# A change to a kernel

A Trainium2 kernel in Tile for eight cores. Each change is traced through the code before it is run; then its result is given, and at the end why.

## The inputs

From the reference program:

~~~python
kernel_name = 'mk_seq_preln_d1_jaxref_r2_9c740d'
~~~

The reference program's inputs, by name, type and shape, before any split over the cores:

~~~text
L0_attn_x: bfloat16 [8, 1024, 512]
L0_attn_W_DQ: bfloat16 [512, 128]
L0_attn_W_UQ: bfloat16 [128, 512]
L0_attn_W_QR: bfloat16 [128, 256]
L0_attn_W_DKV: bfloat16 [512, 128]
L0_attn_W_UK: bfloat16 [128, 512]
L0_attn_W_UV: bfloat16 [128, 512]
L0_attn_W_KR: bfloat16 [512, 16]
L0_attn_W_O: bfloat16 [512, 512]
L0_ffn_w_gate: bfloat16 [1408, 512]
L0_ffn_w_up: bfloat16 [1408, 512]
L0_ffn_w_down: bfloat16 [512, 1408]
~~~

## The kernel

This version passes the check below. Parts that the changes do not touch are left out, as marked.

~~~python
import ml_dtypes
import numpy as np
from concourse import mybir
BF = mybir.dt.bfloat16
F32 = mybir.dt.float32
U16 = mybir.dt.uint16
U32 = mybir.dt.uint32
ALU = mybir.AluOpType
ACTF = mybir.ActivationFunctionType
AX = mybir.AxisListType
CORES = ("core_a", "core_b", "hbm")
S, D, H, DH, DR = 1024, 512, 16, 32, 16
SCALE = 1.0 / float(np.sqrt(np.float32(48.0)))
C80 = 80.0 * SCALE
def input_shard_spec():
    return {
        "L0_attn_x": (CORES, None, None),
        "L0_ffn_w_gate": ("hbm", ("core_a", "core_b")),
        "L0_ffn_w_up": ("hbm", ("core_a", "core_b")),
        "L0_ffn_w_down": (CORES, None),
    }
def _tables():
# ... lines 23 to 27 left out
    tq = np.concatenate([np.ones((32, S), np.float32), cs] * 2, 0)
# ... lines 29 to 34 left out
    onehot = np.zeros((4, 128, 32), np.float32)
# ... lines 36 to 44 left out
    bfc[:, 128:256] = np.tile(selk, (4, 1))
    bfc[:, 256:384] = onehot.transpose(1, 0, 2).reshape(128, 128)
    bfc[:, 384:896] = sel.transpose(1, 0, 2).reshape(128, 512)
    return tq, np.tile(cs, (4, 1)), bfc.astype(ml_dtypes.bfloat16)
class Buf:
    def __init__(self, gr, tag):
        self.gr, self.tag, self.tile, self.ops, self.first = gr, tag, None, [], None
    def __call__(self, dtype=None):
        t = self.tile
        return t if dtype is None else t[:].bitcast(dtype)
class Op:
    __slots__ = ("eng", "dur", "fn", "deps", "p", "acq", "bufs", "end", "n", "start", "lab")
class Graph:
    CROSS, SAME = 0.2, {"P": 0.0, "A": 0.12, "D": 0.13, "G": 0.1, "S": 0.0}
    def __init__(self):
        self.lab = ""
        self.ops, self.wr, self.rd, self.tags, self.late, self.marks = [], {}, {}, {}, {}, {}
    def buf(self, tag):
        return Buf(self, tag)
    def mark(self, name):
        return self.marks.setdefault(name, ("mark", name))
    def op(self, eng, dur, fn, r=(), w=(), p=0.0):
        o = Op()
        o.eng, o.dur, o.fn, o.p, o.acq, o.bufs, o.end, o.n, o.lab = eng, dur, fn, p, [], set(), None, len(self.ops), self.lab
        deps = set()
        for k in r:
            deps.update(self.wr.get(k, ()))
        for k in w:
            deps.update(self.wr.get(k, ()))
            deps.update(self.rd.get(k, ()))
        for k in r:
            self.rd.setdefault(k, []).append(o)
        for k in w:
            self.wr[k] = [o]
            self.rd[k] = []
        for k in list(r) + list(w):
            b = k if isinstance(k, Buf) else k[0]
            if isinstance(b, Buf) and b not in o.bufs:
                o.bufs.add(b)
                b.ops.append(o)
                if b.first is None:
                    b.first = o
                    o.acq.append(b)
        o.deps = [d for d in deps if d is not o]
        self.ops.append(o)
        return o
    def schedule(self):
        left = set(self.ops)
        free = {e: 0.0 for e in "PADGS"}
        hist = {}
        first_of = {}
        out = []
        cands = {e: [o for o in self.ops if o.eng == e] for e in "PADGS"}
        while left:
            best = None
            for e in "PADGS":
                eb = None
                for o in cands[e]:
                    t = free[e]
                    ok = True
                    for d in o.deps:
                        if d.end is None:
                            ok = False
                            break
                        t = max(t, d.end + (self.SAME[e] if d.eng == e else self.CROSS))
                    if not ok:
                        continue
                    for b in o.acq:
                        n = self.tags[b.tag][3]
                        h = hist.setdefault(b.tag, [])
                        same = sum(1 for x in o.acq if x.tag == b.tag)
                        k = len(h) + o.acq.index(b) % same if same > 1 else len(h)
                        if k >= n:
                            old = h[k - n]
                            for d in old.ops:
                                if d.end is None:
                                    ok = False
                                    break
                                t = max(t, d.end + self.CROSS)
                        if not ok:
                            break
                    if not ok:
                        continue
                    if eb is None or (t < eb[0] - 0.02) or (t <= eb[0] + 0.02 and o.p < eb[1].p):
                        eb = (t, o)
                if eb is not None and (best is None or eb[0] < best[0]):
                    best = eb
            assert best is not None, "no op can run"
            t, o = best
            o.start, o.end = t, t + o.dur
            free[o.eng] = o.end if o.eng != "S" else free["S"]
            for b in o.acq:
                hist.setdefault(b.tag, []).append(b)
            left.remove(o)
            cands[o.eng].remove(o)
            out.append(o)
        self.span = max(o.end for o in out)
        return out
    def show(self):
        for e in "PADG":
            b = [0.0] * 40
            for o in self.ops:
                if o.eng == e:
                    x = o.start
                    while x < o.end:
                        k = int(x // 10)
                        y = min(o.end, 10 * k + 10)
                        b[k] += y - x
                        x = y + 1e-9
            print("PREDICTED", e, " ".join(f"{10 * v:3.0f}" for v in b[:int(self.span // 10) + 1]))
    def emit(self, o):
        for b in o.acq:
            pool, shape, dt, n = self.tags[b.tag]
            pool = pool or self.late[b.tag][0]
            b.tile = pool.tile(shape, dt, name=b.tag + str(o.n), tag=b.tag)
        o.fn()
def kernel(tc, ins, outs):
    nc = tc.nc
    out = outs[0]
    V, SC, G, PE = nc.vector, nc.scalar, nc.gpsimd, nc.tensor
# ... lines 165 to 169 left out
    with contextlib.ExitStack() as st:
        pool = lambda name, bufs: st.enter_context(tc.sbuf_pool(name=name, bufs=bufs))
        pp = lambda name, bufs: st.enter_context(tc.psum_pool(name=name, bufs=bufs))
        cst = pool("cst", 1)
        pools = {n: pool(f"r{n}", n) for n in (1, 2, 3, 6)}
        ps_s = pp("ps_s", 2)
        ps_o = pp("ps_o", 1)
        ps_u = pp("ps_u", 1)
        ps_a = pp("ps_a", 2)
        wq1_cm = tc.sbuf_pool(name="wq1", bufs=1)
        wq1 = wq1_cm.__enter__()
        xt = cst.tile([128, 8, 512], BF, name="xt")
        xv = ins["L0_attn_x"][:, :, :].rearrange("o (t p) d -> p (o t) d", p=128)
        nc.sync.dma_start(out=xt[:, 0:2, :], in_=xv[:, 0:2, :])
        wdq = cst.tile([128, 4, 128], BF, name="wdq")
        wdkv = cst.tile([128, 4, 128], BF, name="wdkv")
        wkr0 = cst.tile([128, 4, 16], BF, name="wkr0")
        wuq0 = cst.tile([128, 512], BF, name="wuq0")
        wqr0 = cst.tile([128, 256], BF, name="wqr0")
        wuk0 = cst.tile([128, 512], BF, name="wuk0")
        wuv = cst.tile([128, 512], BF, name="wuv")
        wo = cst.tile([128, 4, 512], BF, name="wo")
        tq = cst.tile([128, S], F32, name="tq")
        cst32 = cst.tile([128, S], F32, name="cst32")
        bfc = cst.tile([128, 896], BF, name="bfc")
# ... lines 195 to 205 left out
        wn = wq1.tile([128, 2112], BF, name="wn")
# ... lines 207 to 217 left out
        onehot = lambda g: bfc[:, 256 + 32 * g:288 + 32 * g]
        sel = lambda g: bfc[:, 384 + 128 * g:512 + 128 * g]
        mhalf = cst.tile([128, 2], F32, name="mhalf")
        V.memset(mhalf[:], -0.5)
        wkr = cst.tile([128, 4, 32], BF, name="wkr")
        wqp = cst.tile([128, 16, 64], BF, name="wqp")
        wkp = cst.tile([128, 16, 64], BF, name="wkp")
        G.memset(wkp[:], 0.0)
        kT = cst.tile([128, 8, S], BF, name="kT")
        vS = cst.tile([128, 8, 512], BF, name="vS")
        mine = wq1.tile([128, 2112], BF, name="mine")
        wq = wq1.tile([128, 2112], BF, name="wq")
        allw = cst.tile([128, 8, 2112], BF, name="allw")
        opened = []
        gr = Graph()
        op = gr.op
        TAGS = {
            "s": (ps_s, [128, 2, 512], F32, 2), "o": (ps_o, [128, 256], F32, 1), "u": (ps_u, [128, 256], F32, 1),
            "ab": (ps_a, [128, 512], F32, 2),
            "pb": (pools[6], [128, 2, 512], BF, 6),
        }
        for n, shape, dt, k in (
                ("xn", [128, 512], BF, 2), ("xnT", [128, 4, 256], BF, 2), ("cT", [128, 512], BF, 2), ("krp", [128, 256], BF, 2),
                ("qb", [128, 512], BF, 2), ("qT", [128, 8, 256], BF, 2), ("osb", [128, 4, 256], BF, 3), ("usb", [128, 256], F32, 1),
                ("rec", [128, 256], BF, 3), ("oT", [128, 4, 256], BF, 2), ("x2", [128, 512], F32, 3), ("ob", [128, 512], BF, 2),
                ("xq", [128, 512], BF, 3), ("xqT", [128, 4, 128], BF, 3), ("h", [128, 1408], BF, 3), ("hT", [128, 11, 128], BF, 2),
                ("th", [128, 352], BF, 2), ("us", [128, 352], BF, 2), ("vx", [128, 512], BF, 2), ("mx", [128, 512], BF, 2),
                ("vh", [128, 704], BF, 3), ("mh", [128, 704], BF, 3), ("am", [128, 44], F32, 3), ("sc", [128, 44], BF, 3),
                ("ri", [128, 44], BF, 3)):
            TAGS[n] = (pools[k], shape, dt, k)
        gr.tags = TAGS
        TAGS["ev"] = (None, [128, 8, 512], BF, 2)
        gr.late["ev"] = opened
        B = gr.buf
        pe = lambda cols: cols / 1950.0
        dv = lambda n, x=1: 0.065 + n / (960.0 * x)
        ac = lambda n: 0.05 + n * 0.000833
        def setup_weights(p):
            KR, QP, KP = gr.mark("wkr"), gr.mark("wqp"), gr.mark("wkp")
            def swap_pairs(dst, src, w, p):
                d = dst.rearrange("p h (i t) -> p h i t", t=2)
                s = src.rearrange("p h (i t) -> p h i t", t=2)
                op("G", 0.4, lambda: G.tensor_scalar_mul(out=d[:, :, :, 0], in0=s[:, :, :, 1], scalar1=-1.0), w=[w], p=p)
                op("G", 0.2, lambda: G.tensor_copy(out=d[:, :, :, 1], in_=s[:, :, :, 0]), w=[w], p=p)
            op("G", 0.2, lambda: G.tensor_copy(out=wkr[:, :, 0:16], in_=wkr0[:]), r=[gr.mark("wload")], w=[KR], p=p)
            swap_pairs(wkr[:, :, 16:32], wkr0[:], KR, p)
            op("G", 0.6, lambda: G.tensor_copy(out=wqp[:, :, 0:32], in_=wuq0[:].rearrange("p (h d) -> p h d", d=32)),
               r=[gr.mark("wload")], w=[QP], p=p)
            qr0 = wqr0[:].rearrange("p (h d) -> p h d", d=16)
            op("G", 0.35, lambda: G.tensor_copy(out=wqp[:, :, 32:48], in_=qr0), w=[QP], p=p)
            swap_pairs(wqp[:, :, 48:64], qr0, QP, p)
            op("G", 0.6, lambda: G.tensor_copy(out=wkp[:, :, 0:32], in_=wuk0[:].rearrange("p (h d) -> p h d", d=32)), w=[KP], p=p)
        def layernorm(src, dst, rd, p):
            st6, mv, ve, rs = B("st6"), B("mv"), B("ve"), B("rs")
            op("D", 0.6, lambda: V.bn_stats(out=st6()[:], in_=src()), r=rd, w=[st6], p=p)
            op("D", 0.08, lambda: V.bn_aggr(out=mv()[:], in_=st6()[:]), r=[st6], w=[mv], p=p)
            op("D", 0.07, lambda: V.tensor_scalar_add(out=ve()[:], in0=mv()[:, 1:2], scalar1=1e-5), r=[mv], w=[ve], p=p)
            op("G", 0.6, lambda: G.tensor_tensor(out=rs()[:], in0=ve()[:], in1=mhalf[:, 0:1], op=ALU.pow), r=[ve], w=[rs], p=p)
            return mv, rs
        for n, shape in (("st6", [128, 6]), ("mv", [128, 2]), ("ve", [128, 1]), ("rs", [128, 1])):
            TAGS[n] = (pools[6], shape, F32, 6)
        def project(ci, p):
# ... lines 280 to 287 left out
                op("D", dv(512, 2), lambda mv=mv, rs=rs, xn=xn, src=src: V.tensor_scalar(
                    out=xn()[:], in0=src(), scalar1=mv()[:, 0:1], scalar2=rs()[:, 0:1], op0=ALU.subtract, op1=ALU.mult),
                    r=[mv, rs], w=[xn], p=p)
                def tr(xn=xn, ab=ab):
                    pt = ab(BF)[:, 0:512].rearrange("p (c q) -> p c q", c=4)
                    for c in range(4):
                        PE.transpose(pt[:, c, :], xn()[:, 128 * c:128 * c + 128], ident)
# ... lines 295 to 299 left out
            def mm_c():
                for c in range(4):
                    PE.matmul(ab1()[:, 0:256], wdq[:, c, :], xnT()[:, c, :], start=(c == 0), stop=(c == 3))
                for c in range(4):
                    PE.matmul(ab1()[:, 256:512], wdkv[:, c, :], xnT()[:, c, :], start=(c == 0), stop=(c == 3))
            def mm_kr():
                for c in range(4):
                    PE.matmul(ab2()[32 * c:32 * c + 32, 0:256], wkr[:, c, :], xnT()[:, c, :], start=True, stop=True)
# ... lines 308 to 310 left out
            op("D", dv(256), lambda: V.tensor_tensor(out=krp()[:], in0=ab2()[:, 0:256], in1=cst32[:, c0:c0 + 256], op=ALU.mult),
               r=[ab2], w=[krp], p=p + 2)
            for i, pr in enumerate((0, 2, 4, 6)):
                pi = p + 3 + 1.5 * i
                abq, abk, qb = B("ab"), B("ab"), B("qb")
                def mm_q(abq=abq, pr=pr):
                    for z in range(2):
                        PE.matmul(abq()[:, 256 * z:256 * z + 256], wqp[:, 2 * (pr + z):2 * (pr + z) + 2, :], cT()[:, 0:256],
                                  start=True, stop=True)
                def mm_k(abk=abk, pr=pr):
                    for z in range(2):
                        o = abk()[:, 256 * z:256 * z + 256]
                        PE.matmul(o, wkp[:, 2 * (pr + z):2 * (pr + z) + 2, :], cT()[:, 256:512], start=True, stop=False)
                        PE.matmul(o, selk, krp()[:], start=False, stop=True)
                def rope(abq=abq, pr=pr):
                    V.tensor_tensor(out=qT()[:, pr:pr + 2, :], in0=abq()[:].rearrange("p (z q) -> p z q", z=2),
                                    in1=tq[:, c0:c0 + 256].unsqueeze(1).to_broadcast([128, 2, 256]), op=ALU.mult)
                op("P", pe(512), mm_q, r=[cT, gr.mark("wqp")], w=[abq], p=pi)
                op("D", dv(512), rope, r=[abq], w=[(qT, i)], p=pi)
                op("P", pe(1024), mm_k, r=[cT, krp, gr.mark("wkp")], w=[abk], p=pi)
                op("A", ac(512), lambda abk=abk, pr=pr: SC.copy(
                    out=kT[:, pr:pr + 2, c0:c0 + 256], in_=abk()[:].rearrange("p (z q) -> p z q", z=2)),
# ... lines 333 to 340 left out
        def attention(ci, p, dp):
            qT, osb, usb, rec, pu = qTs[ci], B("osb"), B("usb"), B("rec"), B("u")
            last = 2 * ci + 1
            recs[ci] = (rec, osb)
            for g in range(4):
                po = B("o")
                gr.lab = f"att{ci}.{g}"
                for u in range(ci + 1):
                    diag = u == ci
                    pbs = []
                    for pr in (2 * g, 2 * g + 1):
                        sp, pb = B("s"), B("pb")
                        pbs.append(pb)
                        w = 384 if diag else 512
                        def qk(sp=sp, pr=pr, u=u, diag=diag):
                            for jj in range(2):
                                j = 2 * u + jj
                                q0 = 128 if (diag and jj == 1) else 0
                                for a in range(2):
                                    PE.matmul(sp()[:, a, 256 * jj:256 * jj + 256 - q0],
                                              kT[64 * a:64 * a + 64, pr, 128 * j:128 * j + 128],
                                              qT()[64 * a:64 * a + 64, pr, q0:256], start=True, stop=True)
                        def mask(pb=pb):
                            blk = pb()[:].rearrange("p a (b q) -> p a b q", b=2)[:, :, :, 0:128]
                            G.affine_select(out=blk, in_=blk, pattern=[[0, 2], [0, 2], [1, 128]], base=0,
                                            channel_multiplier=-1, compare_op=ALU.is_ge, fill=0.0)
                        op("P", pe(w) + 0.11, qk, r=[(qT, g), gr.mark(("kT", u, g))], w=[sp], p=p - 3)
                        op("A", ac(2 * w), lambda sp=sp, pb=pb, w=w: SC.activation(
                            out=pb()[:, :, 0:w], in_=sp()[:, :, 0:w], func=ACTF.Exp, scale=SCALE), r=[sp], w=[pb], p=p)
                        if diag:
                            op("G", 0.56, mask, w=[pb], p=p)
                        p += dp
                    def av(pbs=pbs, u=u, g=g, diag=diag, po=po):
                        for jj in range(2):
                            j = 2 * u + jj
                            q0 = 128 if (diag and jj == 1) else 0
                            for what in range(2):
                                for r in range(4):
                                    h = 4 * g + r
                                    rhs = pbs[r // 2]()[:, r % 2, 256 * jj:256 * jj + 256 - q0]
                                    if what == 0:
                                        PE.matmul(po()[32 * r:32 * r + 32, q0:256], vS[:, j, 32 * h:32 * h + 32], rhs,
                                                  start=(j == 0), stop=(j == last), skip_group_check=True)
                                    else:
                                        PE.matmul(pu()[32 * r:32 * r + 32, q0:256], onehot(g), rhs,
                                                  start=(j == 0 and g == 0), stop=(j == last and g == 3), skip_group_check=True)
                    op("P", pe(768 if diag else 1024) + 0.11, av, r=pbs + [gr.mark(("v", u, 0)), gr.mark(("v", u, 1))],
                       w=[po, pu], p=p)
                op("A", ac(256), lambda po=po, g=g: SC.copy(out=osb()[:, g, :], in_=po()[:]), r=[po], w=[(osb, g)], p=p)
            op("A", ac(256), lambda: SC.copy(out=usb()[:], in_=pu()[:]), r=[pu], w=[usb], p=p)
            def recip():
                with nc.allow_low_precision(reason="softmax normaliser in bf16"):
                    V.reciprocal(out=rec()[:], in_=usb()[:])
            op("D", 1.7, recip, r=[usb], w=[rec], p=p - 5)
        def prep_weights(p):
            gr.lab = "prep"
            wqm = []
            for (f0, f1) in ((0, 768), (768, 1408), (1408, 2112)):
                n = f1 - f0
                nb = n // 16
                am = wq1.tile([128, nb], F32, name=f"wam{f0}")
                sc = wq1.tile([128, nb], F32, name=f"wsc{f0}")
                ri = wq1.tile([128, nb], F32, name=f"wri{f0}")
                v = wq1.tile([128, n], F32, name=f"wv{f0 // 1408}", tag="wv" + str(f0 == 768))
                m = wq1.tile([128, n], F32, name=f"wm{f0}", tag="wm" + str(f0 == 768))
                k = gr.mark(("wp", f0 == 768))
                e16 = lambda t: t.rearrange("p (b e) -> p b e", e=16)
                wn_ = wn[:, f0:f1]
                def fin(v=v, sc=sc, f0=f0, f1=f1, n=n, nb=nb):
                    if f0 < 1408:
                        G.tensor_tensor(out=wq[:, f0:f1].rearrange("p (i e b) -> p i b e", e=16, b=8),
                                        in0=v[:].rearrange("p (i b e) -> p i b e", e=16, b=8),
                                        in1=sc[:].rearrange("p (i b) -> p i b", b=8).unsqueeze(3).to_broadcast([128, n // 128, 8, 16]),
                                        op=ALU.mult)
                    else:
                        G.tensor_tensor(out=wq[:, 1408:2112].rearrange("p (e b) -> p b e", e=16), in0=e16(v[:]),
                                        in1=sc[:].unsqueeze(2).to_broadcast([128, 44, 16]), op=ALU.mult)
                D = lambda x, f, **kw: op("D", dv(n, x), f, w=[k], p=p, **kw)
# ... lines 419 to 436 left out
                def tr(i0=i0, i1=i1, ab=ab):
                    for i in range(i0, i1):
                        PE.transpose(ab(BF)[:, 128 * (i - i0):128 * (i - i0) + 128], wq[:, 128 * i:128 * i + 128], ident)
                op("P", pe(128 * n), tr, r=[wqm[0 if i0 == 0 else 1]], w=[ab], p=p)
                for gu in range(2):
                    def cp(gu=gu, i0=i0, i1=i1, n=n, ab=ab):
                        src = ab(BF)[:, 0:128 * n].rearrange("p (i f) -> p i f", f=128)[:, :, 64 * gu:64 * gu + 64]
                        dst = mine[:, 704 * gu:704 * gu + 704].rearrange("p (e i b) -> p i b e", e=16, b=4)[:, i0:i1]
                        SC.copy(out=dst, in_=src.rearrange("p i (b e) -> p i b e", e=16))
# ... lines 446 to 450 left out
            def tr_d():
                p0, p1 = bl(ab0), bl(ab1)
                for q in range(5):
                    PE.transpose(p0[:, q, :], wd[0:64, 128 * q:128 * q + 128], lo)
                PE.transpose(p0[0:64, 5, :], wd[0:64, 640:704], lo)
                for q in range(5):
                    PE.transpose(p1[:, 1 + q, :], wd[64:128, 64 + 128 * q:192 + 128 * q], hi)
                PE.transpose(p1[64:128, 0, :], wd[64:128, 0:64], hi)
            op("P", pe(1024), tr_d, r=[wqm[2]], w=[ab0, ab1], p=p)
            def cp_d():
                md = mine[:, 1408:2112].rearrange("p (q m) -> p q m", m=64)
                p0, p1 = bl(ab0), bl(ab1)
                SC.copy(out=md[:, 0:5, :], in_=p0[:, 0:5, :])
                SC.copy(out=md[0:64, 5, :], in_=p0[0:64, 5, :])
                SC.copy(out=md[:, 6:11, :], in_=p1[:, 1:6, :])
                SC.copy(out=md[64:128, 5, :], in_=p1[64:128, 0, :])
            op("A", 0.9, cp_d, r=[ab0, ab1], w=[(mm, "d")], p=p)
            def gather():
                with tc.collective(replica_groups=[list(range(8))], shared_outs=[allw[:]], sems=1) as cc:
                    (rv,) = cc.sems
                    cc.remote_dma_broadcast_einops(allw[:], mine[:], remote_sem=rv, repeat="R p f -> S p R f")
                    cc.wait_inc(rv, 16, acquire=[allw[:]])
                wq1_cm.__exit__(None, None, None)
                opened.append(st.enter_context(tc.sbuf_pool(name="evp", bufs=2, reuse_waits="tile")))
            op("G", 0.4, gather, r=[(mm, (0, 0)), (mm, (0, 1)), (mm, (6, 0)), (mm, (6, 1)), (mm, "d")], w=[gr.mark("gath")], p=p)
            op("S", 14.0, lambda: None, r=[gr.mark("gath")], w=[gr.mark("allw")], p=p)
        def quant(dst, key, o, b, vt, mt, mul, p):
            n = o * 16 * b
            am, sc, ri, v, m = B("am"), B("sc"), B("ri"), B(vt), B(mt)
            f3 = lambda t: t[:, 0:o * b].rearrange("p (o b) -> p o b", o=o)
            f4 = lambda t: t.rearrange("p (o e b) -> p o e b", e=16, b=b)
            bc = lambda t: f3(t).unsqueeze(2).to_broadcast([128, o, 16, b])
            def rcp():
                with nc.allow_low_precision(reason="block scale in bf16"):
                    V.reciprocal(out=ri()[:, 0:o * b], in_=am()[:, 0:o * b])
            op("D", dv(n), lambda: V.tensor_reduce(out=f3(am()), in_=f4(dst()).rearrange("p o e b -> p o b e"), op=ALU.max, axis=AX.X,
                                                   apply_absolute_value=True), r=[key], w=[am], p=p)
            op("D", 0.09, lambda: V.tensor_scalar(out=am()[:, 0:o * b], in0=am()[:, 0:o * b], scalar1=1.0 / 6.0, scalar2=1e-12 / mul,
                                                  op0=ALU.mult, op1=ALU.max), w=[am], p=p)
            op("D", 0.065 + 0.0062 * o * b, rcp, r=[am], w=[ri], p=p)
            op("D", dv(n, 2), lambda: V.tensor_tensor(out=f4(v()[:]), in0=f4(dst()), in1=bc(ri()), op=ALU.mult), r=[key, ri], w=[v], p=p)
            op("G", 0.15, lambda: G.tensor_scalar(out=sc()[:, 0:o * b], in0=am()[:, 0:o * b], scalar1=mul, scalar2=0.0,
                                                  op0=ALU.mult, op1=ALU.add), r=[am], w=[sc], p=p)
            op("D", dv(n, 4), lambda: V.tensor_scalar(out=m()[:].bitcast(U16), in0=v()[:].bitcast(U16), scalar1=0x7F80, scalar2=0x0040,
                                                      op0=ALU.bitwise_and, op1=ALU.bitwise_or), r=[v], w=[m], p=p)
            op("D", dv(n, 4), lambda: V.tensor_scalar(out=m()[:], in0=m()[:], scalar1=1.5, scalar2=64.0, op0=ALU.max, op1=ALU.mult),
               w=[m], p=p)
            op("D", dv(n, 2), lambda: V.tensor_tensor(out=v()[:], in0=v()[:], in1=m()[:], op=ALU.add), r=[m], w=[v], p=p)
            op("D", dv(n, 2), lambda: V.tensor_tensor(out=v()[:], in0=v()[:], in1=m()[:], op=ALU.subtract), r=[m], w=[v], p=p)
            op("G", 0.03 + 0.00195 * n, lambda: G.tensor_tensor(out=f4(dst()), in0=f4(v()[:]), in1=bc(sc()), op=ALU.mult),
               r=[v, sc], w=[key], p=p)
        def ffn(ci, p):
            rec, osb = recs[ci]
            gr.lab = f"norm{ci}"
            oT = B("oT")
            for g in range(4):
                ab = B("ab")
                op("P", pe(256), lambda ab=ab, g=g: PE.matmul(ab()[:, 0:256], sel(g), rec()[:], start=True, stop=True),
                   r=[rec], w=[ab], p=p)
                op("D", dv(256), lambda ab=ab, g=g: V.tensor_tensor(out=oT()[:, g, :], in0=ab()[:, 0:256], in1=osb()[:, g, :], op=ALU.mult),
                   r=[ab, (osb, g)], w=[(oT, g)], p=p)
            T = []
            for t in range(2):
# ... lines 514 to 516 left out
                def wout(ab=ab, t=t):
                    for g in range(4):
                        PE.matmul(ab()[:], oT()[:, g, 128 * t:128 * t + 128], wo[:, g, :], start=(g == 0), stop=(g == 3))
                pt = p + 0.8 + 8 * t
                op("P", pe(2048), wout, r=[(oT, g) for g in range(4)], w=[ab], p=pt)
                op("D", dv(512), lambda ab=ab, t=t, x2=x2: V.tensor_tensor(out=x2()[:], in0=ab()[:], in1=xt[:, 2 * ci + t, :], op=ALU.add),
                   r=[ab], w=[x2], p=pt)
                mv, rs = layernorm(lambda x2=x2: x2()[:], None, [x2], pt)
                op("D", dv(512, 1), lambda x2=x2, mv=mv, rs=rs, xq=xq: V.tensor_scalar(
                    out=xq()[:].rearrange("p (c e b) -> p c b e", e=16, b=8), in0=x2()[:].rearrange("p (c b e) -> p c b e", e=16, b=8),
                    scalar1=mv()[:, 0:1], scalar2=rs()[:, 0:1], op0=ALU.subtract, op1=ALU.mult), r=[x2, mv, rs], w=[xq], p=pt)
                quant(lambda xq=xq: xq()[:], xq, 4, 8, "vx", "mx", 1.0, pt)
                abx = B("ab")
                def xtr(abx=abx, xq=xq):
                    for c in range(4):
                        PE.transpose(abx(BF)[:, 128 * c:128 * c + 128], xq()[:, 128 * c:128 * c + 128], ident)
# ... lines 533 to 536 left out
                for cc in range(4):
# ... lines 538 to 544 left out
                    else:
                        bg, bu = B("ab"), B("ab")
                        gs, us_ = (lambda b=bg: b()[:, 0:352]), (lambda b=bu: b()[:, 0:352])
                    def mm(dst, off, hf=hf, xqT=xqT):
                        for c in range(4):
                            PE.matmul(dst(), xqT()[:, c, :], allw[:, 2 * c + hf, off:off + 352], start=(c == 0), stop=(c == 3))
                    op("P", pe(1408), lambda gs=gs, o=o, mm=mm: mm(gs, o), r=[xqT, gr.mark("allw")], w=[bg], p=pt)
                    op("A", ac(352), lambda gs=gs, th=th: SC.activation(out=th()[:], in_=gs(), func=ACTF.Tanh, scale=0.5), r=[bg], w=[th], p=pt)
                    op("D", dv(352), lambda gs=gs, th=th: V.scalar_tensor_tensor(out=th()[:], in0=th()[:], scalar=1.0, in1=gs(), op0=ALU.add, op1=ALU.mult),
                       r=[bg], w=[th], p=pt)
                    op("P", pe(1408), lambda us_=us_, o=o, mm=mm: mm(us_, 704 + o), r=[xqT, gr.mark("allw")], w=[bu], p=pt + 0.1)
                    op("A", ac(352), lambda us_=us_, us=us: SC.copy(out=us()[:], in_=us_()), r=[bu], w=[us], p=pt + 0.1)
                    op("G", 0.03 + 352 * 0.00195, lambda th=th, us=us, h=h, cc=cc: G.tensor_tensor(
                        out=h()[:, 352 * cc:352 * cc + 352], in0=th()[:], in1=us()[:], op=ALU.mult), r=[th, us], w=[(h, hf)], p=pt)
                    if cc % 2 == 1:
                        quant(lambda h=h, hf=hf: h()[:, 704 * hf:704 * hf + 704], (h, hf), 1, 44, "vh", "mh", 0.5, pt)
                for k, (q0, q1) in enumerate(((0, 5), (5, 11))):
                    abh = B("ab")
                    def htr(abh=abh, q0=q0, q1=q1, h=h):
                        for q in range(q0, q1):
                            PE.transpose(abh(BF)[:, 128 * (q - q0):128 * (q - q0) + 128], h()[:, 128 * q:128 * q + 128], ident)
# ... lines 566 to 569 left out
                abd = B("ab")
                def down(q0, q1, abd=abd, hT=hT):
                    for q in range(q0, q1):
                        PE.matmul(abd()[:].rearrange("p (r m) -> p r m", m=64), hT()[:, q, :], allw[:, :, 1408 + 64 * q:1472 + 64 * q],
                                  start=(q == 0), stop=(q == 10))
                op("P", pe(2560), lambda down=down: down(0, 5), r=[(hT, 0), (hT, 1)], w=[abd], p=pt)
                op("P", pe(3072), lambda down=down: down(5, 11), r=[(hT, 0), (hT, 1)], w=[abd], p=pt - 1)
                op("D", dv(512), lambda abd=abd, x2=x2, ob=ob: V.tensor_tensor(out=ob()[:], in0=abd()[:], in1=x2()[:], op=ALU.add),
                   r=[abd, x2], w=[ob], p=pt - 5)
                ev = B("ev")
                def send(ev=ev, ob=ob):
                    with tc.collective(replica_groups=[list(range(8))], shared_outs=[ev()[:]], sems=1) as cc:
                        (rv,) = cc.sems
                        cc.remote_dma_broadcast_einops(ev()[:], ob()[:], remote_sem=rv, repeat="R p f -> S p R f")
                        cc.wait_inc(rv, 16, acquire=[ev()[:]])
                def store(ev=ev, t=t):
                    r0 = 256 * ci + 128 * t
                    nc.sync.dma_start(out=out[:, r0:r0 + 128, :].rearrange("r p d -> p r d"), in_=ev()[:])
# ... lines 588 to 590 left out
        qTs, recs = {}, {}
        at = (18.0, 29.0, 51.0, 83.0, 126.0)
# ... lines 593 to 597 left out
        for ci in range(4):
            if ci < 3:
                project(ci + 1, at[ci + 1] - 14.0)
            attention(ci, at[ci], 0.8)
# ... lines 602 to 605 left out
        E = mybir.EngineType
# ... lines 607 to 610 left out
~~~

## The check

Each version is built for the chip and then run in the instruction-level simulator with its race detector on. The run must end, and the outputs must be finite and agree with the reference within bounds. A version can fail by a data race, a semaphore race, a deadlock, NaN or inf, wrong values, a read of memory that it has not written, or a refusal by the build. The simulator fills memory that was never written with NaN and refuses most reads of bytes that still belong to an earlier tile. Tile gives a tile its slot at its first write; tiles of one tag take their slots in the order in which the code first writes them, while other ready work may be reordered; a deadlock over slots is found when the kernel is built.

## Change 1, to the kernel above

~~~diff
--- before.py
+++ after.py
@@ -53,8 +53,9 @@
         t = self.tile
         return t if dtype is None else t[:].bitcast(dtype)
 class Op:
-    __slots__ = ("eng", "dur", "fn", "deps", "p", "acq", "bufs", "end", "n", "start", "lab")
+    __slots__ = ("eng", "dur", "fn", "deps", "p", "acq", "bufs", "end", "n", "start", "lab", "why")
 class Graph:
+    WIN = 0.03
     CROSS, SAME = 0.2, {"P": 0.0, "A": 0.12, "D": 0.13, "G": 0.1, "S": 0.0}
     def __init__(self):
         self.lab = ""
@@ -63,7 +64,7 @@
         return Buf(self, tag)
     def mark(self, name):
         return self.marks.setdefault(name, ("mark", name))
-    def op(self, eng, dur, fn, r=(), w=(), p=0.0):
+    def op(self, eng, dur, fn, r=(), w=(), p=0.0, acq=()):
         o = Op()
         o.eng, o.dur, o.fn, o.p, o.acq, o.bufs, o.end, o.n, o.lab = eng, dur, fn, p, [], set(), None, len(self.ops), self.lab
         deps = set()
@@ -77,7 +78,7 @@
         for k in w:
             self.wr[k] = [o]
             self.rd[k] = []
-        for k in list(r) + list(w):
+        for k in list(r) + list(w) + list(acq):
             b = k if isinstance(k, Buf) else k[0]
             if isinstance(b, Buf) and b not in o.bufs:
                 o.bufs.add(b)
@@ -85,59 +86,78 @@
                 if b.first is None:
                     b.first = o
                     o.acq.append(b)
+                else:
+                    deps.add(b.first)
         o.deps = [d for d in deps if d is not o]
         self.ops.append(o)
         return o
     def schedule(self):
-        left = set(self.ops)
-        free = {e: 0.0 for e in "PADGS"}
-        hist = {}
-        first_of = {}
-        out = []
-        cands = {e: [o for o in self.ops if o.eng == e] for e in "PADGS"}
-        while left:
+        engs = "PADGS"
+        free = {e: 0.0 for e in engs}
+        hist, out = {}, []
+        self.prev = {}
+        succ = {o: [] for o in self.ops}
+        need = {}
+        avail = {e: [] for e in engs}
+        for o in self.ops:
+            o.end = None
+            need[o] = len(o.deps)
+            for d in o.deps:
+                succ[d].append(o)
+            if not o.deps:
+                avail[o.eng].append((o, 0.0, None))
+        def ring_time(o):
+            t, who = 0.0, None
+            cnt = {}
+            for b in o.acq:
+                n, h = self.tags[b.tag][3], hist.setdefault(b.tag, [])
+                k = len(h) + cnt.get(b.tag, 0) - n
+                cnt[b.tag] = cnt.get(b.tag, 0) + 1
+                if k >= 0:
+                    if k >= len(h):
+                        return None
+                    for d in h[k].ops:
+                        if d.end is None:
+                            return None
+                        if d.end + self.CROSS > t:
+                            t, who = d.end + self.CROSS, ("ring " + b.tag, d)
+            return t, who
+        for _ in range(len(self.ops)):
             best = None
-            for e in "PADGS":
-                eb = None
-                for o in cands[e]:
-                    t = free[e]
-                    ok = True
-                    for d in o.deps:
-                        if d.end is None:
-                            ok = False
-                            break
-                        t = max(t, d.end + (self.SAME[e] if d.eng == e else self.CROSS))
-                    if not ok:
-                        continue
-                    for b in o.acq:
-                        n = self.tags[b.tag][3]
-                        h = hist.setdefault(b.tag, [])
-                        same = sum(1 for x in o.acq if x.tag == b.tag)
-                        k = len(h) + o.acq.index(b) % same if same > 1 else len(h)
-                        if k >= n:
-                            old = h[k - n]
-                            for d in old.ops:
-                                if d.end is None:
-                                    ok = False
-                                    break
-                                t = max(t, d.end + self.CROSS)
-                        if not ok:
-                            break
-                    if not ok:
-                        continue
-                    if eb is None or (t < eb[0] - 0.02) or (t <= eb[0] + 0.02 and o.p < eb[1].p):
-                        eb = (t, o)
-                if eb is not None and (best is None or eb[0] < best[0]):
-                    best = eb
+            for e in engs:
+                ready = []
+                for x in avail[e]:
+                    rt = ring_time(x[0]) if x[0].acq else (0.0, None)
+                    if rt is not None:
+                        ready.append((max(free[e], x[1], rt[0]), x, rt))
+                if ready:
+                    lim = min(x[0] for x in ready) + self.WIN
+                    eb = min((x for x in ready if x[0] <= lim), key=lambda x: (x[1][0].p, x[1][0].n))
+                    if best is None or eb[0] < best[0]:
+                        best = eb
             assert best is not None, "no op can run"
-            t, o = best
+            t, x, rt = best
+            o, td, who = x
+            o.why = ("eng", self.prev.get(o.eng))
+            if t > free[o.eng]:
+                o.why = ("dep", who) if td >= rt[0] else rt[1]
             o.start, o.end = t, t + o.dur
-            free[o.eng] = o.end if o.eng != "S" else free["S"]
+            self.prev[o.eng] = o
+            if o.eng != "S":
+                free[o.eng] = o.end
             for b in o.acq:
-                hist.setdefault(b.tag, []).append(b)
-            left.remove(o)
-            cands[o.eng].remove(o)
+                hist[b.tag].append(b)
+            avail[o.eng].remove(x)
             out.append(o)
+            for q in succ[o]:
+                need[q] -= 1
+                if need[q] == 0:
+                    tq, w = 0.0, None
+                    for d in q.deps:
+                        y = d.end + (self.SAME[q.eng] if d.eng == q.eng else self.CROSS)
+                        if y > tq:
+                            tq, w = y, d
+                    avail[q.eng].append((q, tq, w))
         self.span = max(o.end for o in out)
         return out
     def show(self):
@@ -171,11 +191,10 @@
         pool = lambda name, bufs: st.enter_context(tc.sbuf_pool(name=name, bufs=bufs))
         pp = lambda name, bufs: st.enter_context(tc.psum_pool(name=name, bufs=bufs))
         cst = pool("cst", 1)
-        pools = {n: pool(f"r{n}", n) for n in (1, 2, 3, 6)}
+        pools = {n: pool(f"r{n}", n) for n in (1, 2, 3, 4, 6)}
         ps_s = pp("ps_s", 2)
         ps_o = pp("ps_o", 1)
-        ps_u = pp("ps_u", 1)
-        ps_a = pp("ps_a", 2)
+        ps_a = pp("ps_a", 3)
         wq1_cm = tc.sbuf_pool(name="wq1", bufs=1)
         wq1 = wq1_cm.__enter__()
         xt = cst.tile([128, 8, 512], BF, name="xt")
@@ -226,22 +245,21 @@
         kT = cst.tile([128, 8, S], BF, name="kT")
         vS = cst.tile([128, 8, 512], BF, name="vS")
         mine = wq1.tile([128, 2112], BF, name="mine")
-        wq = wq1.tile([128, 2112], BF, name="wq")
+        wq = wn
         allw = cst.tile([128, 8, 2112], BF, name="allw")
         opened = []
         gr = Graph()
         op = gr.op
         TAGS = {
-            "s": (ps_s, [128, 2, 512], F32, 2), "o": (ps_o, [128, 256], F32, 1), "u": (ps_u, [128, 256], F32, 1),
-            "ab": (ps_a, [128, 512], F32, 2),
+            "s": (ps_s, [128, 2, 512], F32, 2), "ou": (ps_o, [128, 512], F32, 1), "ab": (ps_a, [128, 512], F32, 3),
             "pb": (pools[6], [128, 2, 512], BF, 6),
         }
         for n, shape, dt, k in (
                 ("xn", [128, 512], BF, 2), ("xnT", [128, 4, 256], BF, 2), ("cT", [128, 512], BF, 2), ("krp", [128, 256], BF, 2),
                 ("qb", [128, 512], BF, 2), ("qT", [128, 8, 256], BF, 2), ("osb", [128, 4, 256], BF, 3), ("usb", [128, 256], F32, 1),
-                ("rec", [128, 256], BF, 3), ("oT", [128, 4, 256], BF, 2), ("x2", [128, 512], F32, 3), ("ob", [128, 512], BF, 2),
-                ("xq", [128, 512], BF, 3), ("xqT", [128, 4, 128], BF, 3), ("h", [128, 1408], BF, 3), ("hT", [128, 11, 128], BF, 2),
-                ("th", [128, 352], BF, 2), ("us", [128, 352], BF, 2), ("vx", [128, 512], BF, 2), ("mx", [128, 512], BF, 2),
+                ("rec", [128, 256], BF, 3), ("oT", [128, 4, 256], BF, 2), ("x2", [128, 512], F32, 4), ("ob", [128, 512], BF, 2),
+                ("xq", [128, 512], BF, 4), ("xqT", [128, 4, 128], BF, 3), ("h", [128, 1408], BF, 3), ("hT", [128, 11, 128], BF, 3),
+                ("th", [128, 352], BF, 3), ("us", [128, 352], BF, 3), ("vx", [128, 512], BF, 3), ("mx", [128, 512], BF, 3),
                 ("vh", [128, 704], BF, 3), ("mh", [128, 704], BF, 3), ("am", [128, 44], F32, 3), ("sc", [128, 44], BF, 3),
                 ("ri", [128, 44], BF, 3)):
             TAGS[n] = (pools[k], shape, dt, k)
@@ -326,7 +344,13 @@
                     V.tensor_tensor(out=qT()[:, pr:pr + 2, :], in0=abq()[:].rearrange("p (z q) -> p z q", z=2),
                                     in1=tq[:, c0:c0 + 256].unsqueeze(1).to_broadcast([128, 2, 256]), op=ALU.mult)
                 op("P", pe(512), mm_q, r=[cT, gr.mark("wqp")], w=[abq], p=pi)
-                op("D", dv(512), rope, r=[abq], w=[(qT, i)], p=pi)
+                if ci == 0:
+                    op("D", dv(512), rope, r=[abq], w=[(qT, i)], p=pi)
+                else:
+                    op("A", ac(512), lambda abq=abq, qb=qb: SC.copy(out=qb()[:], in_=abq()[:]), r=[abq], w=[qb], p=pi)
+                    op("G", 1.03, lambda qb=qb, pr=pr: G.tensor_tensor(
+                        out=qT()[:, pr:pr + 2, :], in0=qb()[:].rearrange("p (z q) -> p z q", z=2),
+                        in1=tq[:, c0:c0 + 256].unsqueeze(1).to_broadcast([128, 2, 256]), op=ALU.mult), r=[qb], w=[(qT, i)], p=pi)
                 op("P", pe(1024), mm_k, r=[cT, krp, gr.mark("wkp")], w=[abk], p=pi)
                 op("A", ac(512), lambda abk=abk, pr=pr: SC.copy(
                     out=kT[:, pr:pr + 2, c0:c0 + 256], in_=abk()[:].rearrange("p (z q) -> p z q", z=2)),
@@ -339,11 +363,10 @@
                     op("A", ac(512), lambda abv=abv, t=t: SC.copy(out=vS[:, 2 * ci + t, :], in_=abv()[:]),
                        r=[abv], w=[gr.mark(("v", ci, t))], p=pi)
         def attention(ci, p, dp):
-            qT, osb, usb, rec, pu = qTs[ci], B("osb"), B("usb"), B("rec"), B("u")
+            qT, osb, usb, rec, pu = qTs[ci], B("osb"), B("usb"), B("rec"), B("ou")
             last = 2 * ci + 1
             recs[ci] = (rec, osb)
             for g in range(4):
-                po = B("o")
                 gr.lab = f"att{ci}.{g}"
                 for u in range(ci + 1):
                     diag = u == ci
@@ -370,7 +393,7 @@
                         if diag:
                             op("G", 0.56, mask, w=[pb], p=p)
                         p += dp
-                    def av(pbs=pbs, u=u, g=g, diag=diag, po=po):
+                    def av(pbs=pbs, u=u, g=g, diag=diag):
                         for jj in range(2):
                             j = 2 * u + jj
                             q0 = 128 if (diag and jj == 1) else 0
@@ -379,15 +402,15 @@
                                     h = 4 * g + r
                                     rhs = pbs[r // 2]()[:, r % 2, 256 * jj:256 * jj + 256 - q0]
                                     if what == 0:
-                                        PE.matmul(po()[32 * r:32 * r + 32, q0:256], vS[:, j, 32 * h:32 * h + 32], rhs,
+                                        PE.matmul(pu()[32 * r:32 * r + 32, q0:256], vS[:, j, 32 * h:32 * h + 32], rhs,
                                                   start=(j == 0), stop=(j == last), skip_group_check=True)
                                     else:
-                                        PE.matmul(pu()[32 * r:32 * r + 32, q0:256], onehot(g), rhs,
+                                        PE.matmul(pu()[32 * r:32 * r + 32, 256 + q0:512], onehot(g), rhs,
                                                   start=(j == 0 and g == 0), stop=(j == last and g == 3), skip_group_check=True)
                     op("P", pe(768 if diag else 1024) + 0.11, av, r=pbs + [gr.mark(("v", u, 0)), gr.mark(("v", u, 1))],
-                       w=[po, pu], p=p)
-                op("A", ac(256), lambda po=po, g=g: SC.copy(out=osb()[:, g, :], in_=po()[:]), r=[po], w=[(osb, g)], p=p)
-            op("A", ac(256), lambda: SC.copy(out=usb()[:], in_=pu()[:]), r=[pu], w=[usb], p=p)
+                       w=[(pu, "o"), (pu, "u")], p=p)
+                op("A", ac(256), lambda g=g: SC.copy(out=osb()[:, g, :], in_=pu()[:, 0:256]), r=[(pu, "o")], w=[(osb, g)], p=p)
+            op("A", ac(256), lambda: SC.copy(out=usb()[:], in_=pu()[:, 256:512]), r=[(pu, "u")], w=[usb], p=p)
             def recip():
                 with nc.allow_low_precision(reason="softmax normaliser in bf16"):
                     V.reciprocal(out=rec()[:], in_=usb()[:])
@@ -465,16 +488,21 @@
                 SC.copy(out=md[:, 6:11, :], in_=p1[:, 1:6, :])
                 SC.copy(out=md[64:128, 5, :], in_=p1[64:128, 0, :])
             op("A", 0.9, cp_d, r=[ab0, ab1], w=[(mm, "d")], p=p)
-            def gather():
-                with tc.collective(replica_groups=[list(range(8))], shared_outs=[allw[:]], sems=1) as cc:
-                    (rv,) = cc.sems
-                    cc.remote_dma_broadcast_einops(allw[:], mine[:], remote_sem=rv, repeat="R p f -> S p R f")
-                    cc.wait_inc(rv, 16, acquire=[allw[:]])
-                wq1_cm.__exit__(None, None, None)
-                opened.append(st.enter_context(tc.sbuf_pool(name="evp", bufs=2, reuse_waits="tile")))
-            op("G", 0.4, gather, r=[(mm, (0, 0)), (mm, (0, 1)), (mm, (6, 0)), (mm, (6, 1)), (mm, "d")], w=[gr.mark("gath")], p=p)
-            op("S", 14.0, lambda: None, r=[gr.mark("gath")], w=[gr.mark("allw")], p=p)
-        def quant(dst, key, o, b, vt, mt, mul, p):
+            def gather(lo_, hi_, last):
+                def f():
+                    with tc.collective(replica_groups=[list(range(8))], shared_outs=[allw[:, :, lo_:hi_]], sems=1) as cc:
+                        (rv,) = cc.sems
+                        cc.remote_dma_broadcast_einops(allw[:, :, lo_:hi_], mine[:, lo_:hi_], remote_sem=rv, repeat="R p f -> S p R f")
+                        cc.wait_inc(rv, 16, acquire=[allw[:, :, lo_:hi_]])
+                    if last:
+                        wq1_cm.__exit__(None, None, None)
+                        opened.append(st.enter_context(tc.sbuf_pool(name="evp", bufs=2, reuse_waits="tile")))
+                return f
+            op("G", 0.4, gather(0, 1408, False), r=[(mm, (0, 0)), (mm, (0, 1)), (mm, (6, 0)), (mm, (6, 1))], w=[gr.mark("gath")], p=p)
+            op("S", 9.5, lambda: None, r=[gr.mark("gath")], w=[gr.mark("allw")], p=p)
+            op("G", 0.4, gather(1408, 2112, True), r=[(mm, "d")], w=[gr.mark("gath"), gr.mark("opened")], p=p)
+            op("S", 14.0, lambda: None, r=[gr.mark("gath")], w=[gr.mark("alld")], p=p)
+        def quant(dst, key, o, b, vt, mt, mul, p, fast=False):
             n = o * 16 * b
             am, sc, ri, v, m = B("am"), B("sc"), B("ri"), B(vt), B(mt)
             f3 = lambda t: t[:, 0:o * b].rearrange("p (o b) -> p o b", o=o)
@@ -497,12 +525,16 @@
                w=[m], p=p)
             op("D", dv(n, 2), lambda: V.tensor_tensor(out=v()[:], in0=v()[:], in1=m()[:], op=ALU.add), r=[m], w=[v], p=p)
             op("D", dv(n, 2), lambda: V.tensor_tensor(out=v()[:], in0=v()[:], in1=m()[:], op=ALU.subtract), r=[m], w=[v], p=p)
-            op("G", 0.03 + 0.00195 * n, lambda: G.tensor_tensor(out=f4(dst()), in0=f4(v()[:]), in1=bc(sc()), op=ALU.mult),
-               r=[v, sc], w=[key], p=p)
+            ME = V if fast else G
+            op("D" if fast else "G", dv(n, 2) if fast else 0.03 + 0.00195 * n, lambda: ME.tensor_tensor(
+                out=f4(dst()), in0=f4(v()[:]), in1=bc(sc()), op=ALU.mult), r=[v, sc], w=[key], p=p)
+        nord = lambda t: t.rearrange("p (c b e) -> p c b e", e=16, b=8)
+        kord = lambda t: t.rearrange("p (c e b) -> p c b e", e=16, b=8)
         def ffn(ci, p):
             rec, osb = recs[ci]
             gr.lab = f"norm{ci}"
             oT = B("oT")
+            fast = ci == 3
             for g in range(4):
                 ab = B("ab")
                 op("P", pe(256), lambda ab=ab, g=g: PE.matmul(ab()[:, 0:256], sel(g), rec()[:], start=True, stop=True),
@@ -519,13 +551,13 @@
                         PE.matmul(ab()[:], oT()[:, g, 128 * t:128 * t + 128], wo[:, g, :], start=(g == 0), stop=(g == 3))
                 pt = p + 0.8 + 8 * t
                 op("P", pe(2048), wout, r=[(oT, g) for g in range(4)], w=[ab], p=pt)
-                op("D", dv(512), lambda ab=ab, t=t, x2=x2: V.tensor_tensor(out=x2()[:], in0=ab()[:], in1=xt[:, 2 * ci + t, :], op=ALU.add),
+                op("D", dv(512), lambda ab=ab, t=t, x2=x2: V.tensor_tensor(
+                    out=kord(x2()[:]), in0=nord(ab()[:]), in1=nord(xt[:, 2 * ci + t, :]), op=ALU.add),
                    r=[ab], w=[x2], p=pt)
                 mv, rs = layernorm(lambda x2=x2: x2()[:], None, [x2], pt)
-                op("D", dv(512, 1), lambda x2=x2, mv=mv, rs=rs, xq=xq: V.tensor_scalar(
-                    out=xq()[:].rearrange("p (c e b) -> p c b e", e=16, b=8), in0=x2()[:].rearrange("p (c b e) -> p c b e", e=16, b=8),
-                    scalar1=mv()[:, 0:1], scalar2=rs()[:, 0:1], op0=ALU.subtract, op1=ALU.mult), r=[x2, mv, rs], w=[xq], p=pt)
-                quant(lambda xq=xq: xq()[:], xq, 4, 8, "vx", "mx", 1.0, pt)
+                op("D", dv(512, 2), lambda x2=x2, mv=mv, rs=rs, xq=xq: V.tensor_scalar(
+                    out=xq()[:], in0=x2()[:], scalar1=mv()[:, 0:1], scalar2=rs()[:, 0:1], op0=ALU.subtract, op1=ALU.mult), r=[x2, mv, rs], w=[xq], p=pt)
+                quant(lambda xq=xq: xq()[:], xq, 4, 8, "vx", "mx", 1.0, pt, fast)
                 abx = B("ab")
                 def xtr(abx=abx, xq=xq):
                     for c in range(4):
@@ -548,16 +580,17 @@
                     def mm(dst, off, hf=hf, xqT=xqT):
                         for c in range(4):
                             PE.matmul(dst(), xqT()[:, c, :], allw[:, 2 * c + hf, off:off + 352], start=(c == 0), stop=(c == 3))
-                    op("P", pe(1408), lambda gs=gs, o=o, mm=mm: mm(gs, o), r=[xqT, gr.mark("allw")], w=[bg], p=pt)
+                    op("P", pe(1408), lambda gs=gs, o=o, mm=mm: mm(gs, o), r=[xqT, gr.mark("allw")], w=[bg], acq=[th, us], p=pt)
                     op("A", ac(352), lambda gs=gs, th=th: SC.activation(out=th()[:], in_=gs(), func=ACTF.Tanh, scale=0.5), r=[bg], w=[th], p=pt)
                     op("D", dv(352), lambda gs=gs, th=th: V.scalar_tensor_tensor(out=th()[:], in0=th()[:], scalar=1.0, in1=gs(), op0=ALU.add, op1=ALU.mult),
                        r=[bg], w=[th], p=pt)
                     op("P", pe(1408), lambda us_=us_, o=o, mm=mm: mm(us_, 704 + o), r=[xqT, gr.mark("allw")], w=[bu], p=pt + 0.1)
                     op("A", ac(352), lambda us_=us_, us=us: SC.copy(out=us()[:], in_=us_()), r=[bu], w=[us], p=pt + 0.1)
-                    op("G", 0.03 + 352 * 0.00195, lambda th=th, us=us, h=h, cc=cc: G.tensor_tensor(
+                    ME = V if fast else G
+                    op("D" if fast else "G", dv(352, 2) if fast else 0.03 + 352 * 0.00195, lambda ME=ME, th=th, us=us, h=h, cc=cc: ME.tensor_tensor(
                         out=h()[:, 352 * cc:352 * cc + 352], in0=th()[:], in1=us()[:], op=ALU.mult), r=[th, us], w=[(h, hf)], p=pt)
                     if cc % 2 == 1:
-                        quant(lambda h=h, hf=hf: h()[:, 704 * hf:704 * hf + 704], (h, hf), 1, 44, "vh", "mh", 0.5, pt)
+                        quant(lambda h=h, hf=hf: h()[:, 704 * hf:704 * hf + 704], (h, hf), 1, 44, "vh", "mh", 0.5, pt, fast)
                 for k, (q0, q1) in enumerate(((0, 5), (5, 11))):
                     abh = B("ab")
                     def htr(abh=abh, q0=q0, q1=q1, h=h):
@@ -572,9 +605,10 @@
                     for q in range(q0, q1):
                         PE.matmul(abd()[:].rearrange("p (r m) -> p r m", m=64), hT()[:, q, :], allw[:, :, 1408 + 64 * q:1472 + 64 * q],
                                   start=(q == 0), stop=(q == 10))
-                op("P", pe(2560), lambda down=down: down(0, 5), r=[(hT, 0), (hT, 1)], w=[abd], p=pt)
+                op("P", pe(2560), lambda down=down: down(0, 5), r=[(hT, 0), (hT, 1), gr.mark("alld")], w=[abd], p=pt)
                 op("P", pe(3072), lambda down=down: down(5, 11), r=[(hT, 0), (hT, 1)], w=[abd], p=pt - 1)
-                op("D", dv(512), lambda abd=abd, x2=x2, ob=ob: V.tensor_tensor(out=ob()[:], in0=abd()[:], in1=x2()[:], op=ALU.add),
+                op("D", dv(512), lambda abd=abd, x2=x2, ob=ob: V.tensor_tensor(
+                    out=nord(ob()[:]), in0=nord(abd()[:]), in1=kord(x2()[:]), op=ALU.add),
                    r=[abd, x2], w=[ob], p=pt - 5)
                 ev = B("ev")
                 def send(ev=ev, ob=ob):
@@ -598,7 +632,7 @@
         for ci in range(4):
             if ci < 3:
                 project(ci + 1, at[ci + 1] - 14.0)
-            attention(ci, at[ci], 0.8)
+            attention(ci, at[ci], 1.35)
             ffn(ci, at[ci + 1] - 10.0)
         order = gr.schedule()
         gr.show()
~~~

### Trace

1. The diff, hunk by hunk.
 - `Op` gains a slot `why`. `Graph` gains `WIN`. `op` gains `acq=`, and a non-first user of a buffer now depends on `b.first`.
 - `schedule` is rewritten with ready lists and `ring_time`.
 - Pool size 4 is added. `ps_u` is removed and `ps_a` goes from 2 to 3 banks.
 - `wq` becomes an alias of `wn`. Tags "o" and "u" become one tag "ou", `[128, 512]` F32, with 1 slot. Rings x2, xq, hT, th, us, vx and mx grow.
 - The rope for ci > 0 runs as an ACT copy to `qb`, then a GpSimd multiply.
 - `av` writes `pu[:, 0:256]` for values and `pu[:, 256:512]` for sums. The copies follow.
 - `gather` is split at column 1408, with new marks "alld" and "opened".
 - `quant` and `ffn` get `fast`. x2 is held in `kord` order. The ffn matmul acquires th and us early. The attention step becomes 1.35.

2. Scheduler. Could `deps.add(b.first)` make an op depend on itself? It sits in the `else` of `b.first is None`, and `o.deps` drops `o`, so it cannot. `ring_time` requires every op of `h[k]` to have an end before a new buffer of that tag is acquired. Emission follows the schedule order, so every access to the old tile is emitted before the first write of the new one. For th with 3 slots, the fourth acquire waits for all ops of the first. No slot cycle comes from that.

3. PSUM space. "s" is 2 slots of 4096 B, or 4 banks. "ou" is 512 × 4 = 2048 B, or 1 bank, and "ab" takes 3. The total is 8 of 8, which fits.

4. SBUF space, per partition.
 - Printed `cst` tiles come to 90784 B (allw 33792, kT 16384, xt and vS 8192 each, the rest 24224).
 - The rings come to 99584 B after growth, with 32 B padding.
 - wq1 is wn 4224 + mine 4224 + small tiles 1632 + wv and wm 11264 = 21344 B. It loses 4224 through the alias.
 - The sum is 211712 B against about 208 KiB (about 212,800 B), so the printed tiles leave about 1,100 B. The later evp needs 16384 B, which is less than wq1. Tiles in the left-out lines cannot be counted.

5. `wq = wn`. Does `fin` overwrite unread weights? It writes `wq[:, f0:f1]` from `v` and `sc`, the same columns that its own chunk took as `wn_ = wn[:, f0:f1]`. The other chunks use disjoint columns. The middle of the chain is left out, and Tile tracks accesses to the one tile in any case.

6. The `av` accumulation, ci = 0, g = 0, u = 0, last = 1. The two accumulations now share one bank. Each matmul writes 32 partitions at `32 * r`, so one quadrant. The PSUM page of the Trainium skill says that a starting matmul clears the written bits of the whole 2 KiB bank in the quadrants it writes, and that a later non-starting matmul overwrites where the bit is clear. Do the starts of one half hit the open group of the other?
 - j = 0, what = 0: `start=(j == 0)` is true. Quadrant r, columns 0:256 are written and their bits set.
 - j = 0, what = 1: `start=(j == 0 and g == 0)` is true. All bits of quadrant r are cleared, those of columns 0:256 included. Columns 256:512 are written and set.
 - j = 1, what = 0, q0 = 128: start is false, and the bits of columns 128:256 are clear. The product overwrites the j = 0 partial sum. Group 0 has lost key block 0 for the last 128 queries.
 - j = 1, what = 1: the bits of columns 384:512 are set, so this one adds.

7. The same loop at g = 1. At j = 0, what = 0, start is true again, so quadrant r loses every bit, including those of the sums in columns 256:512. Then `PE.matmul(pu()[..., 256 + q0:512], onehot(g), rhs, start=False)` finds clear bits and overwrites. The sums of g = 0 are replaced by the output of `onehot(1)`. At j = 1 both halves have set bits and add correctly. g = 2 and g = 3 repeat this, so after g = 3 the sum half holds only `onehot(3)`'s products. In the earlier code `po` and `pu` lay in separate banks, and neither start reached the other. `skip_group_check=True` stands on both matmuls, so the group check is not what meets this.

8. Could scheduling avoid this? The matmuls are issued in program order inside one `av`, and the skill's TensorE page says that matmuls start and complete in program order. The copy of `(pu, "o")` is ordered by the keys and touches no bits. The loss occurs on every schedule.

9. What follows in value. `_tables` fills `onehot` in lines left out. The printed allocation is `np.zeros((4, 128, 32))`, and one accumulator holds the sums of all four groups in 32 rows per quadrant. For the groups to remain separable, `onehot(3)` must be zero in the columns of groups 0 to 2. Its overwrite therefore puts exact 0 in those rows. `usb` copies them, and `V.reciprocal(out=rec()[:], in_=usb()[:])` gives inf. Then `PE.matmul(ab()[:, 0:256], sel(g), rec()[:])` contracts over all 128 rows of `rec`, and zero weights times inf give NaN. Were the unseen table not separable, wrong finite values would remain instead.

10. The gather split. Is `allw` read before arrival? Gate and up read columns below 1408 behind `gr.mark("allw")`. `down(0, 5)` reads behind "alld", and `down(5, 11)` follows it through `abd`. `ev` needs `opened`; its send reads `ob`, which follows `down` and hence the second gather. Each collective takes its own semaphore and waits for its own columns.

11. Layout of x2. `kord(x2)` and `nord(ab)`, `nord(xt)` index alike as (c, b, e). Layer norm does not depend on order, and the final add goes from `kord(x2)` back to `nord(ob)`. This closes.

12. Operands. The GpSimd rope reads `qb` and `tq`, both in SBUF, and ACT does the PSUM read, as GpSimd must not. `fast` moves SBUF-only multiplies to VectorE. These are legal.

13. Weighing. The bank shared by values and sums breaks the accumulation on every schedule: key block 0 is lost for g = 0, and the sums of groups 0 to 2 become zero. The likely first sign is inf from the reciprocal, then NaN. Wrong finite values come second, should the hidden table differ. A tight SBUF total is the remaining, weaker risk. The forecast is a failure by inf or NaN.

Verdict before the run: it produces NaN or inf (chance of passing: 4 in 100).

### Result

The version produced NaN or inf.

~~~text
concourse.bass_interp.WorkerFailure: Worker process crashed during simulation: 1 (exit code 1), 2 (exit code 1), 3 (exit code 1), 4 (exit code 1), 5 (exit code 1), 6 (exit code 1), 7 (exit code 1), 8 (exit code 1)
Worker 1 raised bass_rust.NonfiniteError: rec169_482 has 31744 nonfinite elements, 96.875%
(The other workers' errors are in this exception's `raised`, and on stderr.)
~~~

## Trying a fix

Steps 6, 7 and 9 hold. In `rec169_482`, 31744 = 124 × 256: likely one finite row per quadrant, that of `onehot(3)`. A repair must keep both halves' partial sums; one start per quadrant and group, with sums added in `usb`, keeps the shared bank.

~~~diff
--- before.py
+++ after.py
@@ -407,9 +407,13 @@
                                     else:
                                         PE.matmul(pu()[32 * r:32 * r + 32, 256 + q0:512], onehot(g), rhs,
-                                                  start=(j == 0 and g == 0), stop=(j == last and g == 3), skip_group_check=True)
+                                                  start=False, stop=(j == last), skip_group_check=True)
                     op("P", pe(768 if diag else 1024) + 0.11, av, r=pbs + [gr.mark(("v", u, 0)), gr.mark(("v", u, 1))],
                        w=[(pu, "o"), (pu, "u")], p=p)
                 op("A", ac(256), lambda g=g: SC.copy(out=osb()[:, g, :], in_=pu()[:, 0:256]), r=[(pu, "o")], w=[(osb, g)], p=p)
-            op("A", ac(256), lambda: SC.copy(out=usb()[:], in_=pu()[:, 256:512]), r=[(pu, "u")], w=[usb], p=p)
+                if g == 0:
+                    op("A", ac(256), lambda: SC.copy(out=usb()[:], in_=pu()[:, 256:512]), r=[(pu, "u")], w=[usb], p=p)
+                else:
+                    op("D", dv(256), lambda: V.tensor_tensor(out=usb()[:], in0=pu()[:, 256:512], in1=usb()[:], op=ALU.add),
+                       r=[(pu, "u")], w=[usb], p=p)
             def recip():
                 with nc.allow_low_precision(reason="softmax normaliser in bf16"):
~~~

The value start at j = 0 clears the quadrant; the first sum matmul then overwrites clear bits, and later ones add in both halves. Each group's sums leave PSUM before the next start, ordered by `(pu, "u")`. No space is added. `usb` has one slot, now held from g = 0, but the single "ou" slot keeps its acquisitions in order. A hidden collective or precision fault remains the main risk; a pass is likelier. Chance of passing: 77 in 100.

The patched version passed the check.

The pass confirms the cause: with one start per quadrant and group in the shared bank and the sums added in `usb`, the check is clean, though the patched version was not run on a chip. The patch cures the fault and keeps three "ab" banks. It adds three VectorE adds per `ci`, and the next group's `av` now waits for the sum read too. No other printed accumulation shows the slip. The `onehot(3)` row remains a guess at left-out lines.

## Why change 1 failed

The rule comes from the Trainium skill's PSUM page: a start matmul clears the written bits of the whole 2 KiB bank in each quadrant it writes, and a later matmul without start overwrites wherever its bit is clear. Before the change, `po` and `pu` lay in separate banks, which kept each half out of the other's reach.

On a chip the harm is the same kind: the page measured this bit clearing on trn2, where sums are lost with no error raised.

The trace in hindsight. Steps 6 and 7 decided it. One sentence of step 10 is wrong as worded: a collective does not wait for its columns. `cc.wait_inc` only declares the coming count, and this core's later reads and writes of the acquired columns wait for it. The failure does not turn on that.

Step 9 inferred the zeros from the unseen `onehot` table. The message supports zeros, but its share of 31 in 32, if whole rows failed, is more than one row per quadrant for each of groups 0 to 2. The NaN through `sel(g)` that it expects was not reached, because the simulator stopped at `rec`. Step 2's emission order also rests on left-out lines.

The space total recounts to 211712 B, about 1,100 B short of about 212,800. The patched version keeps the SBUF rings and passes, so that doubt is settled. The step 6 loss of key block 0 is cured there too, since no sum matmul starts any more.

To carry over. When two PSUM accumulations are merged into one bank, list every start matmul of each in issue order per quadrant, and check that none falls between the first and the last matmul of the other accumulation. A start before the other's first matmul does no harm where the two accumulations use disjoint columns: that matmul then finds clear bits and overwrites.
